# Token-group schedule, input loading order and PE warm-up in a fused ViT tower kernel written in raw Bass

A Trainium2 kernel in raw Bass, reviewed for correctness before it was run.

## The reference

~~~python
import numpy as np
import jax
import jax.numpy as jnp
def _softmax(x, axis=-1):
    return jax.nn.softmax(x, axis=axis)
def _gelu(x):
    return jax.nn.gelu(x, approximate=True)
def _silu(x):
    return jax.nn.silu(x)
def _sigmoid(x):
    return jax.nn.sigmoid(x)
def _layernorm(x, axis=-1, eps=1e-05):
    m = jnp.mean(x, axis=axis, keepdims=True)
    v = jnp.var(x, axis=axis, keepdims=True)
    return (x - m) / jnp.sqrt(v + eps)
def _scatter_add(tgt, idx, src, axis=0):
    return tgt.at[idx].add(src)
def _segment_sum(src, seg, n):
    return jax.ops.segment_sum(src, seg, n)
kernel_name = 'mk_vit_tower_postln_d1_tok_img768_r4_305197'
def setup_inputs(seed: int=0):
    np.random.seed(seed)
    _w = jnp.asarray
    def _rec_inputs():
        import jax
        import jax.numpy as jnp
        _rk = jax.random.key(seed)
        x = -0.000356955 + 1 * jax.random.normal(jax.random.fold_in(_rk, 1), (32, 3, 96, 96), jnp.float32)
        return x
    x = _rec_inputs()
    def _L0_tok_setup():
        import jax, jax.numpy as jnp
        import numpy as np
        PATCH = 16
        EPS = 1e-06
        def _layernorm(x, gamma, beta, eps=EPS):
            mu = jnp.mean(x, axis=-1, keepdims=True)
            var = jnp.var(x, axis=-1, keepdims=True)
            return (x - mu) * jax.lax.rsqrt(var + eps) * gamma + beta
        key = jax.random.key(seed)
        k_x, k_w = jax.random.split(key)
        B, C, H, W = (128, 3, 224, 224)
        patch_dim = C * PATCH * PATCH
        embed_dim = 192
        x = jax.random.normal(k_x, (B, C, H, W), dtype=jnp.float32)
        W_proj = jax.random.normal(k_w, (patch_dim, embed_dim), dtype=jnp.float32) * (1.0 / np.sqrt(patch_dim))
        ln1_g = jnp.ones((patch_dim,), jnp.float32)
        ln1_b = jnp.zeros((patch_dim,), jnp.float32)
        ln2_g = jnp.ones((embed_dim,), jnp.float32)
        ln2_b = jnp.zeros((embed_dim,), jnp.float32)
        return {'x': x, 'W_proj': W_proj, 'ln1_g': ln1_g, 'ln1_b': ln1_b, 'ln2_g': ln2_g, 'ln2_b': ln2_b}
    _L0_tok_all = _L0_tok_setup()
    _L0_tok_in = {k: v for k, v in _L0_tok_all.items() if k in ('W_proj', 'ln1_g', 'ln1_b', 'ln2_g', 'ln2_b')}
    del _L0_tok_all
    def _L0_attn_setup():
        import jax, jax.numpy as jnp
        import numpy as np
        B, N, C, H = (8, 1024, 192, 8)
        key = jax.random.key(seed)
        k1, k2, k3 = jax.random.split(key, 3)
        x = jax.random.normal(k1, (B, N, C), dtype=jnp.float32)
        W_qkv = jax.random.normal(k2, (C, 3 * C), dtype=jnp.float32) * 0.02
        W_proj = jax.random.normal(k3, (C, C), dtype=jnp.float32) * 0.02
        b_proj = jnp.zeros((C,), dtype=jnp.float32)
        temp = jnp.ones((H, 1, 1), dtype=jnp.float32)
        return {'x': x, 'W_qkv': W_qkv, 'W_proj': W_proj, 'b_proj': b_proj, 'temp': temp}
    _L0_attn_all = _L0_attn_setup()
    _L0_attn_in = {k: v for k, v in _L0_attn_all.items() if k in ('W_qkv', 'W_proj', 'b_proj', 'temp')}
    del _L0_attn_all
    def _L0_ffn_setup():
        import jax, jax.numpy as jnp
        import numpy as np
        EPS = 1e-06
        def l2_normalize(x, axis):
            norm = jnp.sqrt(jnp.square(x).sum(axis=axis, keepdims=True))
            return x * (1.0 / (norm + EPS))
        key = jax.random.key(seed)
        ks = jax.random.split(key, 8)
        b, m, d = (32, 256, 192)
        n, p = (8, 4)
        h = d // 8
        X = jax.random.normal(ks[0], (b, m, d), dtype=jnp.float32)
        std_slot = float(np.sqrt(2.0 / (d + n * p)))
        slot_params = jax.random.normal(ks[1], (d, n, p), dtype=jnp.float32) * std_slot
        scale = jnp.ones((), dtype=jnp.float32)
        W_down = jax.random.normal(ks[2], (n, d, h), dtype=jnp.float32) * float(np.sqrt(1.0 / d))
        b_down = jnp.zeros((n, h), dtype=jnp.float32)
        W_up = jax.random.normal(ks[3], (n, h, d), dtype=jnp.float32) * float(np.sqrt(1.0 / h))
        b_up = jnp.zeros((n, d), dtype=jnp.float32)
        return {'X': X, 'slot_params': slot_params, 'scale': scale, 'W_down': W_down, 'b_down': b_down, 'W_up': W_up, 'b_up': b_up}
    _L0_ffn_all = _L0_ffn_setup()
    _L0_ffn_in = {k: v for k, v in _L0_ffn_all.items() if k in ('slot_params', 'scale', 'W_down', 'b_down', 'W_up', 'b_up')}
    del _L0_ffn_all
    return {'x': x, 'L0_tok_W_proj': _L0_tok_in['W_proj'], 'L0_tok_ln1_g': _L0_tok_in['ln1_g'], 'L0_tok_ln1_b': _L0_tok_in['ln1_b'], 'L0_tok_ln2_g': _L0_tok_in['ln2_g'], 'L0_tok_ln2_b': _L0_tok_in['ln2_b'], 'L0_attn_W_qkv': _L0_attn_in['W_qkv'], 'L0_attn_W_proj': _L0_attn_in['W_proj'], 'L0_attn_b_proj': _L0_attn_in['b_proj'], 'L0_attn_temp': _L0_attn_in['temp'], 'L0_ffn_slot_params': _L0_ffn_in['slot_params'], 'L0_ffn_scale': _L0_ffn_in['scale'], 'L0_ffn_W_down': _L0_ffn_in['W_down'], 'L0_ffn_b_down': _L0_ffn_in['b_down'], 'L0_ffn_W_up': _L0_ffn_in['W_up'], 'L0_ffn_b_up': _L0_ffn_in['b_up']}
def reference(x, L0_tok_W_proj, L0_tok_ln1_g, L0_tok_ln1_b, L0_tok_ln2_g, L0_tok_ln2_b, L0_attn_W_qkv, L0_attn_W_proj, L0_attn_b_proj, L0_attn_temp, L0_ffn_slot_params, L0_ffn_scale, L0_ffn_W_down, L0_ffn_b_down, L0_ffn_W_up, L0_ffn_b_up):
    import jax
    import jax.numpy as jnp
    def _L0_tok_ref(x, W_proj, ln1_g, ln1_b, ln2_g, ln2_b):
        import jax, jax.numpy as jnp
        import numpy as np
        PATCH = 16
        EPS = 1e-06
        def _layernorm(x, gamma, beta, eps=EPS):
            mu = jnp.mean(x, axis=-1, keepdims=True)
            var = jnp.var(x, axis=-1, keepdims=True)
            return (x - mu) * jax.lax.rsqrt(var + eps) * gamma + beta
        B, C, H, W = x.shape
        h, w = (H // PATCH, W // PATCH)
        p = x.reshape(B, C, h, PATCH, w, PATCH)
        p = p.transpose(0, 2, 4, 3, 5, 1)
        p = p.reshape(B, h * w, PATCH * PATCH * C)
        p = _layernorm(p, ln1_g, ln1_b)
        y = jnp.einsum('bnd,de->bne', p, W_proj)
        return _layernorm(y, ln2_g, ln2_b)
    def _L0_attn_ref(x, W_qkv, W_proj, b_proj, temp):
        import jax, jax.numpy as jnp
        import numpy as np
        B, N, C, H = (8, 1024, 192, 8)
        b, n, c = x.shape
        h = temp.shape[0]
        d = c // h
        qkv = (x @ W_qkv).reshape(b, n, h, d, 3)
        q, k, v = (qkv[..., 0], qkv[..., 1], qkv[..., 2])
        q = q / jnp.linalg.norm(q, axis=1, keepdims=True)
        k = k / jnp.linalg.norm(k, axis=1, keepdims=True)
        attn = jnp.einsum('bnhd,bnhe->bhde', q, k) * temp
        attn = jax.nn.softmax(attn, axis=-1)
        y = jnp.einsum('bhde,bnhe->bnhd', attn, v).reshape(b, n, c)
        return y @ W_proj + b_proj
    def _L0_ffn_ref(X, slot_params, scale, W_down, b_down, W_up, b_up):
        import jax, jax.numpy as jnp
        import numpy as np
        EPS = 1e-06
        def l2_normalize(x, axis):
            norm = jnp.sqrt(jnp.square(x).sum(axis=axis, keepdims=True))
            return x * (1.0 / (norm + EPS))
        b, m, d = X.shape
        _, n, p = slot_params.shape
        Xn = l2_normalize(X, axis=-1)
        sp = l2_normalize(slot_params, axis=1) * scale
        logits = jnp.einsum('bmd,dnp->bmnp', Xn, sp)
        D = jax.nn.softmax(logits, axis=1)
        C = jax.nn.softmax(logits.reshape(b, m, n * p), axis=2).reshape(b, m, n, p)
        X_tilde = jnp.einsum('bmd,bmnp->bnpd', Xn, D)
        H = jax.nn.gelu(jnp.einsum('bnpd,ndh->bnph', X_tilde, W_down) + b_down[None, :, None, :], approximate=False)
        Y_tilde = jnp.einsum('bnph,nhd->bnpd', H, W_up) + b_up[None, :, None, :]
        Y = jnp.einsum('bnpd,bmnp->bmd', Y_tilde, C)
        return Y
    h = _L0_tok_ref(x, L0_tok_W_proj, L0_tok_ln1_g, L0_tok_ln1_b, L0_tok_ln2_g, L0_tok_ln2_b)
    h = _layernorm(h + _L0_attn_ref(h, L0_attn_W_qkv, L0_attn_W_proj, L0_attn_b_proj, L0_attn_temp), axis=-1)
    h = _layernorm(h + _L0_ffn_ref(h, L0_ffn_slot_params, L0_ffn_scale, L0_ffn_W_down, L0_ffn_b_down, L0_ffn_W_up, L0_ffn_b_up), axis=-1)
    return h
_drawn_inputs = setup_inputs
def setup_inputs(seed=0):
    import zlib
    import numpy as np
    out = dict(_drawn_inputs(seed))
    spreads = {'L0_tok_ln1_g': (1.0, 0.2),
     'L0_tok_ln1_b': (0.0, 0.1),
     'L0_tok_ln2_g': (1.0, 0.2),
     'L0_tok_ln2_b': (0.0, 0.1),
     'L0_attn_b_proj': (0.0, 0.1),
     'L0_attn_temp': (1.0, 0.6),
     'L0_ffn_b_down': (0.0, 0.421),
     'L0_ffn_b_up': (0.0, 0.1)}
    factors = {'L0_attn_W_qkv': 3.573,
     'L0_attn_W_proj': 3.691,
     'L0_ffn_slot_params': 8.0,
     'L0_ffn_W_down': 8.0,
     'L0_ffn_W_up': 3.017}
    for name, (base, spread) in spreads.items():
        noise = np.random.default_rng([zlib.crc32(name.encode()), seed]).standard_normal(out[name].shape)
        drawn = base * np.exp(spread * noise) if base else spread * noise
        out[name] = jnp.asarray(drawn.astype(out[name].dtype))
    for name, factor in factors.items():
        out[name] = (out[name] * factor).astype(out[name].dtype)
    return out
~~~

## The kernel before

This version passed the check below.

Parts that the change does not touch are left out, as marked.

~~~python
from contextlib import ExitStack
import numpy as np
import concourse.bass as bass
from concourse import mybir
F32 = mybir.dt.float32
ACT = mybir.ActivationFunctionType
ALU = mybir.AluOpType
AX = mybir.AxisListType
B, CH, IMG, PATCH = 32, 3, 96, 16
SIDE = IMG // PATCH
TOK = SIDE * SIDE
NTOK = B * TOK
D = 192
HEADS, DH = 8, D // 8
PD = CH * PATCH * PATCH
KC = PD // 128
GI = 3
NG = (B + GI - 1) // GI
F = D // 2
NE, NP = 8, 4
SL = NE * NP
HID = D // 8
HB = ((0, 4), (4, 8), (8, NG))
NEG = -1.0e30
NQN = 2 * GI
NN = NQN + 2 * GI * DH
EPS_TOK, EPS_LN, EPS_L2 = 1e-6, 1e-5, 1e-6
P1 = 3
TOKENS = {0: (3, 4), 1: (5, 6), 2: (7,), 3: (8,), 4: (9,), 5: (10,)}
def late(stage, s, i):
    groups = TOKENS.get(s, ())
    if i < len(groups):
        stage(groups[i])
def turn_step(g):
    return 2 + next((t for t, groups in TOKENS.items() if g in groups), g - P1 - 1)
def turned(s):
    return P1 + sum(len(TOKENS.get(t, ())) for t in range(s - 1))
def at(stage, g, first=0):
    if first <= g < NG:
        stage(g)
def images(g):
    return min(GI, B - g * GI)
def tokens(g):
    return images(g) * TOK
def build(nc, x, x_t, w_tok, ln1_gb, ln2_g, ln2_b, g2col, b2col, w_qk, w_v, w_proj, b_proj, temp, slots, scale,
          w_down, b_down, w_up, b_up, ident_h, imgsel_h, negmask_h, out):
    ctx = ExitStack()
    with ctx:
        def sb(name, shape):
            return ctx.enter_context(nc.sbuf_tensor(name, shape, F32))
        def sem(name):
            return ctx.enter_context(nc.semaphore(name))
        ident = sb("ident", [128, 128])
        imgsel = sb("imgsel", [128, GI])
        negmask = sb("negmask", [128, GI * SL])
        gb1 = sb("gb1", [128, 2, KC])
        gs1 = sb("gs1", [128, KC])
        wt = sb("wt", [128, KC, D])
        wc = sb("wc", [128, KC, D])
        bw = sb("bw", [128, D])
        g2 = sb("g2", [F, 2])
        b2 = sb("b2", [F, 2])
        g2row = sb("g2row", [128, D])
        b2row = sb("b2row", [128, D])
        bprow = sb("bprow", [128, D])
        wqk = sb("wqk", [F, 2, 2, HEADS, DH])
        wv = sb("wv", [F, 2, HEADS, 32])
        wp = sb("wp", [128, 2, D])
        tempc = sb("tempc", [128, 2])
        spraw = sb("spraw", [F, 2, NE, NP])
        spsq = sb("spsq", [F, 2, NE, NP])
        spn = sb("spn", [F, 2, NP])
        spe = sb("spe", [F, 2, NP])
        sp3 = sb("sp3", [F, 2, GI, NE, NP])
        scl = sb("scl", [F, 1])
        wd = sb("wd", [F, 2, NE, HID])
        bd = sb("bd", [128, 2])
        wu = sb("wu", [128, 2, D])
        bu = sb("bu", [GI * SL, D])
        mhalf = sb("mhalf", [128, 1])
        phalf = sb("phalf", [128, 8])
        NB = 4
        xs = sb("xs", [128, NB, PD])
        st1 = sb("st1", [128, 2, 2, 6])
        mv1 = sb("mv1", [128, NG, 2])
        var1 = sb("var1", [128, NG])
        rstd1 = sb("rstd1", [128, NG])
        y1 = sb("y1", [128, NB, D])
        xT = sb("xT", [128, KC * NTOK])
        st2 = sb("st2", [128, 2, 6])
        mv2 = sb("mv2", [128, NG, 2])
        var2 = sb("var2", [128, NG])
        rstd2 = sb("rstd2", [128, NG])
        z = sb("z", [128, NG, D])
        hT = sb("hT", [F, 2, NTOK])
        NK = 3
        qp = sb("qp", [128, NK, HEADS, 32])
        km = sb("km", [128, NK, GI, D])
        sq = sb("sq", [128, 2, 2, HEADS, 32])
        lnn = sb("lnn", [128, 2, NN])
        rn = sb("rn", [128, 2, NN])
        rqt = sb("rqt", [128, 2, 2, GI])
        NS = 4
# ... lines 104 to 109 left out
        NY = 3
# ... lines 111 to 119 left out
        NX = 3
# ... lines 121 to 134 left out
        NQ = 6
# ... lines 136 to 143 left out
        ps = ctx.enter_context(nc.psum_tensor("ps", [128, 8, 512], F32))
        def csp():
            return ps[:, 0, 0:D]
        def bwp():
            return ps[:, 1, 0:D]
        def tokp(g):
            return ps[0:tokens(g), 6 + g % 2 if g < NG - 1 else 7, 0:D]
        def htp(g):
            return ps[0:F, 5, 0:2 * GI * TOK].rearrange("p (f n) -> p f n", f=2)[:, :, 0:tokens(g)]
        def qkp(g):
            return ps[0:tokens(g), 0, 0:2 * D]
        def vp(g):
            return ps[:, 1, 0:2 * GI * TOK].rearrange("p (m n) -> p m n", m=2)[:, :, 0:tokens(g)]
        def nrmp(g):
            return ps[:, 2, 0:NN]
        def nrmq(g):
            return ps[:, 2, 0:NQN].rearrange("p (m i) -> p m i", m=2)
        def nrmk(g):
            return ps[:, 2, NQN:NN].rearrange("p (m i e) -> p m i e", m=2, i=GI)
        def gramp(g):
            return ps[:, 3, 0:2 * GI * DH].rearrange("p (m i e) -> p m i e", m=2, i=GI)[:, :, 0:images(g), :]
        def yp(g):
            return ps[:, 4, 0:2 * GI * (TOK + 1)].rearrange("p (m i n) -> p m i n", m=2, i=GI)
        def prp(g):
            return ps[0:tokens(g), 4, 0:D]
        def xntp(g):
            return ps[0:F, 5, 0:2 * GI * TOK].rearrange("p (f n) -> p f n", f=2)[:, :, 0:tokens(g)]
        def lgp(g):
            return ps[0:tokens(g), 6, 0:images(g) * SL]
        def ltp(g):
            return ps[0:images(g) * SL, 6, 0:tokens(g)]
        def dp(g):
            return ps[0:tokens(g), 7, 0:images(g) * SL]
        def cp(g):
            return ps[0:images(g) * SL, 7, 128:128 + tokens(g)]
        def xtlp(g):
            return ps[0:F, 7, 0:2 * GI * SL].rearrange("p (f s) -> p f s", f=2)[:, :, 0:images(g) * SL]
        def hp(b, ni):
            return ps[:, b % 2, 0:2 * ni * NP].rearrange("p (e i s) -> p e i s", e=2, i=ni)
        def ytp(g):
            return ps[0:images(g) * SL, 2 + g % 2, 0:D]
        def yop(g):
            return ps[0:tokens(g), (4, 1)[g % 2], 0:D]
        x_in = [sem(f"x_in{g}") for g in range(NG)]
        xT_in = [sem(f"xT_in{g}") for g in range(NG)]
        ident_in = sem("ident_in")
        ln1_in = sem("ln1_in")
        wtok_in = [sem(f"wtok_in{i}") for i in range(2)]
        ln2_in = sem("ln2_in")
        wqkv_in = sem("wqkv_in")
        rows_in = sem("rows_in")
        masks_in = sem("masks_in")
        attn_in = sem("attn_in")
        slots_in = sem("slots_in")
        experts_in = sem("experts_in")
        out_done = [sem(f"out_done{i}") for i in range(NQ)]
        cleared = sem("cleared")
        rowsum_ready = sem("rowsum_ready")
        sp_sq = sem("sp_sq")
        sp_sum = sem("sp_sum")
        sp_root = sem("sp_root")
        sp_eps = sem("sp_eps")
        sp_inv = sem("sp_inv")
        sp_scaled = sem("sp_scaled")
        sp_ready = sem("sp_ready")
        gs1_ready = sem("gs1_ready")
        csp_ready = sem("csp_ready")
        wc_ready = sem("wc_ready")
        bwp_ready = sem("bwp_ready")
        bw_ready = sem("bw_ready")
        st1_ready = sem("st1_ready")
        mv1_ready = sem("mv1_ready")
        var1_ready = sem("var1_ready")
        rstd1_ready = sem("rstd1_ready")
        y1_ready = sem("y1_ready")
        tokp_ready = sem("tokp_ready")
        st2_ready = sem("st2_ready")
        mv2_ready = sem("mv2_ready")
        var2_ready = sem("var2_ready")
        rstd2_ready = sem("rstd2_ready")
        n_ready = sem("n_ready")
        htp_ready = sem("htp_ready")
# ... lines 226 to 269 left out
        dm_ready = sem("dm_ready")
        cT_ready = sem("cT_ready")
        xtlp_ready = sem("xtlp_ready")
        xt_ready = sem("xt_ready")
        hp_ready = sem("hp_ready")
        hb_ready = sem("hb_ready")
        ytp_ready = sem("ytp_ready")
        yt_ready = sem("yt_ready")
        yop_ready = sem("yop_ready")
        z2_ready = sem("z2_ready")
        st4_ready = sem("st4_ready")
        mv4_ready = sem("mv4_ready")
        var4_ready = sem("var4_ready")
        rstd4_ready = sem("rstd4_ready")
        sh4_ready = sem("sh4_ready")
        o4_ready = sem("o4_ready")
        block = ctx.enter_context(nc.Block())
        @block.sync
        def _(sp):
            def load_x(g):
                n = tokens(g)
                o = g * GI * TOK * KC
                sp.dma_start(xT[:, o:o + KC * n], x_t[:, o:o + KC * n]).then_inc(xT_in[g], 16)
                if g >= NB:
                    sp.wait_ge(st1_ready, g - NB + 1)
                sp.dma_start(xs[0:n, g % NB, :], x[g * GI * TOK:g * GI * TOK + n, :]).then_inc(x_in[g], 16)
            sp.dma_start(gb1[:, :, :].rearrange("p t k -> p (t k)"), ln1_gb).then_inc(ln1_in, 16)
            for i in range(2):
                k0 = i * KC // 2
                sp.dma_start(wt[:, k0:k0 + KC // 2, :].rearrange("p k e -> p (k e)"),
                             w_tok[:, k0 * D:(k0 + KC // 2) * D]).then_inc(wtok_in[i], 16)
            load_x(0)
            sp.dma_start(ident[:, :], ident_h).then_inc(ident_in, 16)
            load_x(1)
            load_x(2)
            sp.dma_start(g2[:, :], g2col).then_inc(ln2_in, 16)
            sp.dma_start(b2[:, :], b2col).then_inc(ln2_in, 16)
            sp.dma_start(wqk[:, :, :, :, :].rearrange("p f j h d -> p f (j h d)"), w_qk).then_inc(wqkv_in, 16)
            sp.dma_start(wv[:, :, :, :].rearrange("p f h d -> p f (h d)"), w_v).then_inc(wqkv_in, 16)
            load_x(3)
            sp.dma_start(g2row[:, :], ln2_g.partition_broadcast(128)).then_inc(rows_in, 16)
            sp.dma_start(b2row[:, :], ln2_b.partition_broadcast(128)).then_inc(rows_in, 16)
            sp.dma_start(bprow[:, :], b_proj.partition_broadcast(128)).then_inc(rows_in, 16)
            sp.dma_start(imgsel[:, :], imgsel_h).then_inc(masks_in, 16)
            sp.dma_start(negmask[:, :], negmask_h).then_inc(masks_in, 16)
            sp.dma_start(tempc[:, :], temp).then_inc(attn_in, 16)
            sp.dma_start(wp[:, :, :], w_proj).then_inc(attn_in, 16)
            sp.dma_start(spraw[:, :, :, :].rearrange("p f n q -> p f (n q)"),
                         slots.rearrange("(f p) n q -> p f (n q)", f=2)).then_inc(slots_in, 16)
            sp.dma_start(scl[:, :], scale.broadcast_to([F, 1])).then_inc(slots_in, 16)
            for g in range(4, NG):
                load_x(g)
            sp.dma_start(wd[:, :, :, :].rearrange("p f n h -> p f (n h)"), w_down).then_inc(experts_in, 16)
            sp.dma_start(bd[:, :], b_down).then_inc(experts_in, 16)
            sp.dma_start(bu[:, :], b_up).then_inc(experts_in, 16)
            sp.wait_ge(cleared, 6)
            for j in range(4):
                sp.dma_start(wu[32 * j:32 * j + HID, :, :], w_up[j]).then_inc(experts_in, 16)
            ov = out.rearrange("b n d -> (b n) d")
            for g in range(NG):
                sp.wait_ge(o4_ready, g + 1)
                sp.dma_start(ov[g * GI * TOK:g * GI * TOK + tokens(g), :],
                             o4[0:tokens(g), g % NQ, :]).then_inc(out_done[g % NQ], 16)
            for i in range(NQ):
                sp.wait_ge(out_done[i], 16 * len(range(i, NG, NQ)))
        @block.tensor
        def _(pe):
            def column_means():
                pe.wait_ge(gs1_ready, 1)
                for kc in range(KC):
                    if kc % (KC // 2) == 0:
                        pe.wait_ge(wtok_in[kc // (KC // 2)], 16)
                    mm = pe.matmul(csp(), gs1[:, kc:kc + 1].broadcast_to([128, 128]), wt[:, kc, :],
                                   start=kc == 0, stop=kc == KC - 1)
                mm.then_inc(csp_ready, 1)
            def offset():
                for kc in range(KC):
                    mm = pe.matmul(bwp(), gb1[:, 1, kc:kc + 1].broadcast_to([128, 128]), wt[:, kc, :],
                                   start=kc == 0, stop=kc == KC - 1)
                mm.then_inc(bwp_ready, 1)
            def token(g):
                n = tokens(g)
                o = g * GI * TOK * KC
                pe.wait_ge(xT_in[g], 16)
                if g >= 2:
                    pe.wait_ge(y1_ready, g - 1 if g < NG - 1 else g)
                for kc in range(KC):
                    if g == 0:
                        pe.wait_ge(wc_ready, kc + 1)
                    mm = pe.matmul(tokp(g), xT[:, o + kc * n:o + (kc + 1) * n], wc[:, kc, :],
                                   start=kc == 0, stop=kc == KC - 1)
                mm.then_inc(tokp_ready, 1)
            def turn_h(g):
# ... lines 363 to 381 left out
            def norms(g):
# ... lines 383 to 386 left out
                for m in range(2):
                    for j in range(4):
                        pe.matmul(nrmq(g)[32 * j:32 * j + 32, m, 0:ni], sq[0:n, g % 2, 0, 4 * m + j, :],
                                  imgsel[0:n, 0:ni], start=True, stop=True, tile_position=(0, 32 * j))
                for i in range(ni):
                    for j in range(4):
                        mm = pe.matmul(nrmk(g)[32 * j:32 * j + 32, :, i, :],
                                       imgsel[0:n, i:i + 1].broadcast_to([n, 32]),
                                       sq[0:n, g % 2, 1, j::4, 0:DH], start=True, stop=True,
                                       tile_position=(0, 32 * j))
                mm.then_inc(nrmp_ready, 1)
            def gram(g):
# ... lines 399 to 401 left out
                for m in range(2):
                    for j in range(4):
                        h = 4 * m + j
                        mm = pe.matmul(gramp(g)[32 * j:32 * j + 32, m, :, :], qp[0:tokens(g), g % NK, h, :],
                                       km[0:tokens(g), g % NK, 0:images(g), DH * h:DH * h + DH],
                                       start=True, stop=True, tile_position=(0, 32 * j))
                mm.then_inc(gramp_ready, 1)
            def values(g):
                t0 = g * GI * TOK
                if g >= 1:
                    pe.wait_ge(v_ready, g)
                for m in range(2):
                    for f in range(2):
                        mm = pe.matmul(vp(g)[:, m, :], wv[:, f, 4 * m:4 * m + 4, :].rearrange("p h d -> p (h d)"),
                                       hT[:, f, t0:t0 + tokens(g)], start=f == 0, stop=f == 1)
                mm.then_inc(vp_ready, 1)
            def mix(g):
                pe.wait_ge(pc_ready, g + 1)
                pe.wait_ge(v_ready, g + 1)
                if g >= 1:
                    pe.wait_ge(z_ready, g)
                for m in range(2):
                    for i in range(images(g)):
                        for j in range(4):
                            r = slice(32 * j, 32 * j + 32)
                            mm = pe.matmul(yp(g)[r, m, i, :], pc[r, g % 2, GI * m + i, :], vT[r, m, g * GI + i, :],
                                           start=True, stop=True, tile_position=(32 * j, 32 * j))
                mm.then_inc(yp_ready, 1)
            def project(g):
                pe.wait_ge(y_ready, g + 1)
                for m in range(2):
                    mm = pe.matmul(prp(g), yT[:, g % NY, m, 0:images(g), :].rearrange("p i n -> p (i n)"),
                                   wp[:, m, :], start=m == 0, stop=m == 1)
                mm.then_inc(prp_ready, 1)
            def turn_xn(g):
                pe.wait_ge(xn_ready, g + 1)
                pe.wait_ge(hT_ready, turned(g + 4))
                if g >= 1:
                    pe.wait_ge(xnT_ready, g)
                for f in range(2):
                    mm = pe.transpose(xntp(g)[:, f, :], xn[0:tokens(g), g, f * F:(f + 1) * F],
                                      ident[0:tokens(g), 0:tokens(g)])
                mm.then_inc(xntp_ready, 1)
            def logits(g):
                pe.wait_ge(xnT_ready, g + 1)
                if g == 0:
                    pe.wait_ge(sp_ready, 1)
                    pe.wait_ge(y1_ready, NG - 2)
                if g >= 1:
                    pe.wait_ge(eD_ready, g)
                for f in range(2):
                    mm = pe.matmul(lgp(g), xnT[:, g % NX, f, 0:tokens(g)],
                                   sp3[:, f, 0:images(g), :, :].rearrange("p i n q -> p (i n q)"),
# ... lines 455 to 470 left out
            def slot_in(g):
                pe.wait_ge(dm_ready, g + 1)
                pe.wait_ge(cT_ready, g + 1)
                for f in range(2):
                    mm = pe.matmul(xtlp(g)[:, f, :], xn[0:tokens(g), g, f * F:(f + 1) * F],
                                   dm[0:tokens(g), g % NX, 0:images(g) * SL], start=True, stop=True)
                mm.then_inc(xtlp_ready, 1)
            def hidden(b):
# ... lines 479 to 487 left out
                                       tile_position=(0, 32 * j))
                mm.then_inc(hp_ready, 1)
            def slot_out(g):
                i0, ni = g * GI, images(g)
                pe.wait_ge(hb_ready, 1 + sum(g >= e for _, e in HB[:-1]))
                if g >= 2:
                    pe.wait_ge(yt_ready, g - 1)
                for e in range(2):
                    mm = pe.matmul(ytp(g), hb[:, e, i0:i0 + ni, :, :].rearrange("p i n q -> p (i n q)"),
                                   wu[:, e, :], start=e == 0, stop=e == 1)
                mm.then_inc(ytp_ready, 1)
            def combine(g):
                pe.wait_ge(yt_ready, g + 1)
                pe.wait_ge(cT_ready, g + 1)
                if g == 0:
                    pe.wait_ge(z_ready, NG)
                if g == 1:
                    pe.wait_ge(hb_ready, 2)
                if g >= 2:
                    pe.wait_ge(z2_ready, g - 1)
                pe.matmul(yop(g), cT[0:images(g) * SL, g, 0:tokens(g)], yt[0:images(g) * SL, g % NQ, :],
                          start=True, stop=True).then_inc(yop_ready, 1)
            column_means()
            for g in range(P1):
                token(g)
                if g == 0:
                    offset()
                if g == 2:
                    pe.wait_ge(ident_in, 16)
                if g >= 2:
                    turn_h(g - 2)
            pe.wait_ge(wqkv_in, 32)
            pe.wait_ge(masks_in, 32)
            pe.wait_ge(attn_in, 32)
            pe.wait_ge(bw_ready, 1)
            for s in range(17):
                at(values, s - 2)
                at(project, s - 3)
                at(logits, s - 5)
                at(qk, s)
                at(turn_dc, s - 6)
                at(turn_l, s - 5)
                if s < P1 - 1:
                    turn_h(s + 1)
                late(turn_h, s - 2, 0)
                late(token, s, 0)
                at(gram, s - 1)
                at(mix, s - 2)
                late(turn_h, s - 2, 1)
                at(turn_xn, s - 4)
                at(slot_in, s - 6)
                at(norms, s)
                late(token, s, 1)
                if s == NG + 2:
                    pe.wait_ge(experts_in, 16 * (3 + 4))
                    pe.wait_ge(qk_ready, NG)
# ... lines 544 to 558 left out
        def _(dve):
# ... lines 560 to 562 left out
            def token_weights():
                dve.wait_ge(csp_ready, 1)
                for kc in range(KC):
                    dve.scalar_tensor_tensor(wc[:, kc, :], wt[:, kc, :], gb1[:, 0, kc:kc + 1], csp(),
                                             ALU.mult, ALU.subtract).then_inc(wc_ready, 1)
            def token_offset():
                dve.wait_ge(bwp_ready, 1)
                dve.tensor_copy(bw[:, :], bwp()).then_inc(bw_ready, 1)
                dve.wait_ge(bw_ready, 1)
            def x_stats(g):
                n = tokens(g)
                dve.wait_ge(x_in[g], 16)
# ... lines 575 to 578 left out
                ins.then_inc(st1_ready, 1)
            def x_moments(g):
                n = tokens(g)
                dve.wait_ge(st1_ready, g + 1)
# ... lines 583 to 693 left out
                n = tokens(g)
                dve.wait_ge(r3_ready, g + 1)
                dve.tensor_scalar(nrm3[0:n, g:g + 1], r3[0:n, g, 0:1], r3[0:n, g, 1:2], EPS_L2,
                                  ALU.mult, ALU.add).then_inc(nrm3_ready, 1)
            def h1_inverse(g):
                n = tokens(g)
                dve.wait_ge(nrm3_ready, g + 1)
                dve.reciprocal(inv3[0:n, g:g + 1], nrm3[0:n, g:g + 1]).then_inc(inv3_ready, 1)
            def h1(g):
                n = tokens(g)
                dve.wait_ge(r3_ready, g + 1)
                dve.tensor_scalar(z[0:n, g, :], z[0:n, g, :], mv3[0:n, g, 0:1], r3[0:n, g, 0:1],
                                  ALU.subtract, ALU.mult).then_inc(h1_ready, 1)
            def unit_h1(g):
                n = tokens(g)
                dve.wait_ge(h1_ready, g + 1)
                dve.wait_ge(inv3_ready, g + 1)
                dve.tensor_scalar(xn[0:n, g, :], z[0:n, g, :], inv3[0:n, g:g + 1], None,
                                  ALU.mult).then_inc(xn_ready, 1)
            def mask_logits(g):
                n, s = tokens(g), images(g) * SL
                dve.wait_ge(lgp_ready, g + 1)
                if g >= NX:
                    dve.wait_ge(eC_ready, g - NX + 1)
                    dve.wait_ge(ltp_ready, g - NX + 1)
                dve.tensor_tensor(lm[0:n, g % NX, 0:s], lgp(g), negmask[0:n, 0:s], ALU.add).then_inc(lm_ready, 1)
            def max_c(g):
                n, s = tokens(g), images(g) * SL
                if g >= NX:
                    dve.wait_ge(eC_ready, g - NX + 1)
                dve.wait_ge(lm_ready, g + 1)
                dve.tensor_reduce(mC[0:n, g % NX:g % NX + 1], lm[0:n, g % NX, 0:s], AX.X, ALU.max,
                                  negate=True).then_inc(mC_ready, 1)
            def max_d(g):
                s = images(g) * SL
                dve.wait_ge(ltp_ready, g + 1)
                if g >= NX:
                    dve.wait_ge(eD_ready, g - NX + 1)
                dve.tensor_reduce(mD[0:s, g % NX:g % NX + 1], ltp(g), AX.X, ALU.max,
                                  negate=True).then_inc(mD_ready, 1)
            def invert_sums(g):
                n, s = tokens(g), images(g) * SL
                dve.wait_ge(eD_ready, g + 1)
                dve.wait_ge(eC_ready, g + 1)
                dve.reciprocal(rC[0:n, g:g + 1], sC[0:n, g:g + 1])
# ... lines 739 to 769 left out
            def last_moments(g):
                n = tokens(g)
                dve.wait_ge(st4_ready, g + 1)
                dve.bn_aggr(mv4[0:n, g, :], st4[0:n, g % 2, :]).then_inc(mv4_ready, 1)
            def last_shift(g):
                n = tokens(g)
                dve.wait_ge(rstd4_ready, g + 1)
                dve.scalar_tensor_tensor(sh4[0:n, g:g + 1], mv4[0:n, g, 0:1], -1.0, rstd4[0:n, g:g + 1],
                                         ALU.mult, ALU.mult).then_inc(sh4_ready, 1)
            mean_shares()
            token_weights()
            x_stats(0)
            x_moments(0)
            token_offset()
            for s in range(P1):
                at(x_stats, s + 1)
                at(x_moments, s + 1)
                token_out(s)
                token_stats(s)
                at(ln2_norm, s - 1)
                token_moments(s)
            ln2_norm(P1 - 1)
            x_stats(P1 + 1)
            x_moments(P1 + 1)
            for s in range(16):
                if s == 1:
                    slot_sums()
                if s == 3:
                    slot_scale()
                late(x_stats, s + 1, 0)
                at(max_c, s - 5)
                late(token_stats, s - 1, 0)
                at(unit_h1, s - 4)
                at(max_d, s - 5)
                late(token_moments, s - 1, 0)
                at(scales, s - 1)
                late(x_moments, s + 1, 0)
                at(y_sums, s - 2)
                at(scores, s - 1)
                late(token_out, s, 0)
                late(token_stats, s - 1, 1)
                at(y_norm, s - 2)
                at(score_max, s - 1)
                at(invert_sums, s - 5)
                at(score_shift, s - 1)
                late(token_moments, s - 1, 1)
# ... lines 816 to 819 left out
                at(h1_inverse, s - 3)
                late(x_stats, s + 1, 1)
                at(residual, s - 2)
                at(mask_logits, s - 4)
                at(residual_stats, s - 2)
                late(x_moments, s + 1, 1)
                at(take_d, s - 5)
                late(ln2_norm, s - 1, 0)
# ... lines 828 to 839 left out
        def _(act):
# ... lines 841 to 910 left out
                act.wait_ge(xtlp_ready, g + 1)
                act.activation(xt[:, :, i0:i0 + ni, :, :].rearrange("p f i n q -> p f (i n q)"),
                               xtlp(g), ACT.Copy).then_inc(xt_ready, 1)
            def gelu(b):
                i0, i1 = HB[b][0] * GI, min(B, HB[b][1] * GI)
                act.wait_ge(hp_ready, b + 1)
                for n in range(NE):
                    r = slice(32 * (n % 4), 32 * (n % 4) + HID)
                    ins = act.activation(hb[r, n // 4, i0:i1, n, :], hp(b, i1 - i0)[r, n // 4, :, :],
                                         ACT.Gelu, bias=bd[r, n // 4:n // 4 + 1])
                ins.then_inc(hb_ready, 1)
            def last_norm(g):
                n = tokens(g)
                act.wait_ge(sh4_ready, g + 1)
                if g >= NQ:
                    act.wait_ge(out_done[g % NQ], 16 * (g // NQ))
                act.activation(o4[0:n, g % NQ, :], z2[0:n, g % NQ, :], ACT.Identity,
                               bias=sh4[0:n, g:g + 1], scale=rstd4[0:n, g:g + 1]).then_inc(o4_ready, 1)
            act.preload_act_table_set("natural_log_exp_and_others")
            act.wait_ge(ln2_in, 32)
            for g in range(P1 - 2):
                take_h(g)
            act.wait_ge(masks_in, 32)
            act.wait_ge(cleared, 6)
            for s in range(17):
                at(exp_e, s - 2)
                at(take_v, s - 2)
                at(square, s)
                at(take_c, s - 6)
                if s < P1 - 1:
                    take_h(s + 1)
                late(take_h, s - 2, 0)
                at(take_qk, s)
                at(norm_logs, s)
                late(take_h, s - 2, 1)
                at(exp_c, s - 5)
                at(norm_roots, s)
                at(exp_d, s - 5)
                at(take_xn, s - 4)
                at(take_slots, s - 6)
                if s == NG + 4:
                    act.wait_ge(experts_in, 16 * (3 + 4))
                    gelu(0)
            gelu(1)
            gelu(2)
            for g in range(NG):
                last_norm(g)
        @block.gpsimd
        def _(pool):
            pool.memset(mhalf[:, :], -0.5).then_inc(cleared, 1)
            pool.memset(phalf[:, :], 0.5)
            pool.memset(wu[:, :, :], 0.0).then_inc(cleared, 1)
            pool.memset(sq[:, :, :, :, :], 1.0)
            pool.memset(qp[:, :, :, :], 0.0).then_inc(cleared, 1)
            pool.memset(pr[:, :, :, :, :], 0.0).then_inc(cleared, 1)
            pool.memset(vT[:, :, :, TOK:TOK + 1], 1.0).then_inc(cleared, 1)
            pool.memset(hb[:, :, :, :, :], 0.0).then_inc(cleared, 1)
            pool.wait_ge(cleared, 6)
            def ln1_var(g):
                n = tokens(g)
                pool.wait_ge(mv1_ready, g + 1)
                pool.tensor_scalar(var1[0:n, g:g + 1], mv1[0:n, g, 1:2], EPS_TOK, None,
                                   ALU.add).then_inc(var1_ready, 1)
            def ln1_root(g):
                n = tokens(g)
                pool.wait_ge(var1_ready, g + 1)
                pool.tensor_tensor(rstd1[0:n, g:g + 1], var1[0:n, g:g + 1], mhalf[0:n, 0:1],
                                   ALU.pow).then_inc(rstd1_ready, 1)
            def ln2_var(g):
                n = tokens(g)
                pool.wait_ge(mv2_ready, g + 1)
                pool.tensor_scalar(var2[0:n, g:g + 1], mv2[0:n, g, 1:2], EPS_TOK, None,
# ... lines 983 to 1009 left out
                                   ALU.mult).then_inc(pw3_ready, 1)
            def ln3_root(g):
                n = tokens(g)
                pool.wait_ge(pw3_ready, g + 1)
                pool.tensor_tensor(r3[0:n, g, 0:1], pw3[0:n, g, 0:1], mhalf[0:n, 0:1], ALU.pow)
                pool.tensor_tensor(r3[0:n, g, 1:2], pw3[0:n, g, 1:2], phalf[0:n, 0:1],
                                   ALU.pow).then_inc(r3_ready, 1)
            def ln4_root(g):
                n = tokens(g)
                pool.wait_ge(mv4_ready, g + 1)
                pool.tensor_scalar(var4[0:n, g:g + 1], mv4[0:n, g, 1:2], EPS_LN, None,
                                   ALU.add).then_inc(var4_ready, 1)
                pool.wait_ge(var4_ready, g + 1)
                pool.tensor_tensor(rstd4[0:n, g:g + 1], var4[0:n, g:g + 1], mhalf[0:n, 0:1],
                                   ALU.pow).then_inc(rstd4_ready, 1)
            ln1_var(0)
            ln1_root(0)
            for g in range(P1):
                ln1_var(g + 1)
                ln1_root(g + 1)
                ln2_var(g)
                ln2_root(g)
            ln1_var(P1 + 1)
            ln1_root(P1 + 1)
            pool.wait_ge(rows_in, 48)
            pool.tensor_tensor(b2row[:, :], b2row[:, :], bprow[:, :], ALU.add).then_inc(rowsum_ready, 1)
            pool.wait_ge(attn_in, 32)
            pool.wait_ge(rowsum_ready, 1)
            for s in range(16):
                if s == 4:
                    pool.wait_ge(sp_sum, 1)
                    pool.tensor_tensor(spe[:, :, :], spn[:, :, :],
                                       phalf[0:F, :].rearrange("p (f q) -> p f q", f=2), ALU.pow).then_inc(sp_root, 1)
                at(keep_h_offset, s - 5)
                for i in range(2):
                    if s >= 3:
                        late(ln1_var, s - 2, i)
                        late(ln1_root, s - 2, i)
                at(keep_h_gain, s - 2)
                for i in range(2):
                    late(ln2_var, s - 4, i)
                    late(ln2_root, s - 4, i)
                at(q_scale, s - 3)
                at(ln3_var, s - 5)
                at(ln3_root, s - 5)
            for g in range(NG):
                ln4_root(g)
def constants():
    token = np.arange(128) // TOK
    imgsel = (token[:, None] == np.arange(GI)[None, :]).astype(np.float32)
    slot = np.arange(GI * SL) // SL
    negmask = np.where(token[:, None] == slot[None, :], 0.0, NEG).astype(np.float32)
    return {"ident": np.eye(128, dtype=np.float32), "imgsel": imgsel, "negmask": negmask}
def kernel(**inputs):
    import concourse.bacc as _bacc
    from concourse.bass_utils import run_bass_kernel_spmd as _run
    nc = _bacc.Bacc("TRN2", target_bir_lowering=False, num_devices=1)
    arrays, args = {}, []
    w = {k.removeprefix("L0_"): np.asarray(v) for k, v in inputs.items()}
    patches = (w["x"].reshape(B, CH, SIDE, PATCH, SIDE, PATCH).transpose(0, 2, 4, 3, 5, 1)
               .reshape(NTOK, PD))
    arrays["in_x"] = patches
    arrays["in_x_t"] = np.concatenate(
        [patches[g * GI * TOK:g * GI * TOK + tokens(g)].reshape(tokens(g), KC, 128).transpose(2, 1, 0)
         .reshape(128, KC * tokens(g)) for g in range(NG)], axis=1)
    arrays["in_w_tok"] = w["tok_W_proj"].reshape(KC, 128, D).transpose(1, 0, 2).reshape(128, KC * D)
    arrays["in_ln1_gb"] = np.stack([w["tok_ln1_g"], w["tok_ln1_b"]]).reshape(2 * KC, 128).T
    arrays["in_ln2_g"] = w["tok_ln2_g"]
    arrays["in_ln2_b"] = w["tok_ln2_b"]
    arrays["in_g2col"] = w["tok_ln2_g"].reshape(2, F).T
    arrays["in_b2col"] = w["tok_ln2_b"].reshape(2, F).T
    w_qkv = w["attn_W_qkv"].reshape(2, F, HEADS, DH, 3).transpose(1, 0, 4, 2, 3)
    arrays["in_w_qk"] = w_qkv[:, :, 0:2].reshape(F, 2, 2 * D)
    arrays["in_w_v"] = np.pad(w_qkv[:, :, 2], ((0, 0), (0, 0), (0, 0), (0, 32 - DH))).reshape(F, 2, HEADS * 32)
    arrays["in_w_proj"] = np.pad(w["attn_W_proj"].reshape(2, 4, DH, D),
                                 ((0, 0), (0, 0), (0, 32 - DH), (0, 0))).reshape(2, 128, D).transpose(1, 0, 2)
    arrays["in_b_proj"] = w["attn_b_proj"]
    arrays["in_temp"] = np.repeat(w["attn_temp"].reshape(2, 4).T, 32, axis=0)
    arrays["in_slots"] = w["ffn_slot_params"]
    arrays["in_scale"] = w["ffn_scale"].reshape(1, 1)
    arrays["in_w_down"] = w["ffn_W_down"].reshape(NE, 2, F, HID).transpose(2, 1, 0, 3).reshape(F, 2, NE * HID)
    arrays["in_b_down"] = np.pad(w["ffn_b_down"].reshape(2, 4, HID), ((0, 0), (0, 0), (0, 32 - HID))).reshape(2, 128).T
    arrays["in_w_up"] = w["ffn_W_up"].reshape(2, 4, HID, D).transpose(1, 2, 0, 3)
    arrays["in_b_up"] = np.tile(np.repeat(w["ffn_b_up"], NP, axis=0), (GI, 1))
    arrays = {k: np.ascontiguousarray(v) for k, v in arrays.items()}
    for name, a in constants().items():
        arrays[f"const_{name}"] = a
    for name, a in arrays.items():
        args.append(nc.dram_tensor(name, a.shape, mybir.dt.from_np(a.dtype), kind="ExternalInput").ap())
    out = nc.dram_tensor("out_0", (B, TOK, D), F32, kind="ExternalOutput").ap()
# ... lines 1100 to 1103 left out
~~~

## The change

The change aims to shorten the start of the kernel. Groups 4 to 7 move one place later in `TOKENS`, so the prologue carries less work. The loads of groups 4 and 5 are issued ahead of `wp`, `negmask` and the slot parameters, which get semaphores of their own or are waited for only where they are used. The transposed patches are stored group by group, so each load reads one contiguous DRAM block. Nine dummy matmuls on a constant tile `steady` keep the tensor engine busy while the first inputs arrive, so its clock has time to rise.

~~~diff
--- before.py
+++ after.py
@@ -25,9 +25,9 @@
 NQN = 2 * GI
 NN = NQN + 2 * GI * DH
 EPS_TOK, EPS_LN, EPS_L2 = 1e-6, 1e-5, 1e-6
 P1 = 3
-TOKENS = {0: (3, 4), 1: (5, 6), 2: (7,), 3: (8,), 4: (9,), 5: (10,)}
+TOKENS = {0: (3,), 1: (4, 5), 2: (6, 7), 3: (8,), 4: (9,), 5: (10,)}
 def late(stage, s, i):
     groups = TOKENS.get(s, ())
     if i < len(groups):
         stage(groups[i])
@@ -77,8 +77,9 @@
         bd = sb("bd", [128, 2])
         wu = sb("wu", [128, 2, D])
         bu = sb("bu", [GI * SL, D])
         mhalf = sb("mhalf", [128, 1])
+        steady = sb("steady", [128, 128])
         phalf = sb("phalf", [128, 8])
         NB = 4
         xs = sb("xs", [128, NB, PD])
         st1 = sb("st1", [128, 2, 2, 6])
@@ -193,14 +194,17 @@
         wqkv_in = sem("wqkv_in")
         rows_in = sem("rows_in")
         masks_in = sem("masks_in")
         attn_in = sem("attn_in")
+        wp_in = sem("wp_in")
+        negmask_in = sem("negmask_in")
         slots_in = sem("slots_in")
         experts_in = sem("experts_in")
         out_done = [sem(f"out_done{i}") for i in range(NQ)]
         cleared = sem("cleared")
         rowsum_ready = sem("rowsum_ready")
         sp_sq = sem("sp_sq")
+        steady_set = sem("steady_set")
         sp_sum = sem("sp_sum")
         sp_root = sem("sp_root")
         sp_eps = sem("sp_eps")
         sp_inv = sem("sp_inv")
@@ -288,9 +292,10 @@
         def _(sp):
             def load_x(g):
                 n = tokens(g)
                 o = g * GI * TOK * KC
-                sp.dma_start(xT[:, o:o + KC * n], x_t[:, o:o + KC * n]).then_inc(xT_in[g], 16)
+                sp.dma_start(xT[:, o:o + KC * n],
+                             x_t[128 * o:128 * (o + KC * n)].rearrange("(p c) -> p c", p=128)).then_inc(xT_in[g], 16)
                 if g >= NB:
                     sp.wait_ge(st1_ready, g - NB + 1)
                 sp.dma_start(xs[0:n, g % NB, :], x[g * GI * TOK:g * GI * TOK + n, :]).then_inc(x_in[g], 16)
             sp.dma_start(gb1[:, :, :].rearrange("p t k -> p (t k)"), ln1_gb).then_inc(ln1_in, 16)
@@ -310,15 +315,17 @@
             sp.dma_start(g2row[:, :], ln2_g.partition_broadcast(128)).then_inc(rows_in, 16)
             sp.dma_start(b2row[:, :], ln2_b.partition_broadcast(128)).then_inc(rows_in, 16)
             sp.dma_start(bprow[:, :], b_proj.partition_broadcast(128)).then_inc(rows_in, 16)
             sp.dma_start(imgsel[:, :], imgsel_h).then_inc(masks_in, 16)
-            sp.dma_start(negmask[:, :], negmask_h).then_inc(masks_in, 16)
             sp.dma_start(tempc[:, :], temp).then_inc(attn_in, 16)
-            sp.dma_start(wp[:, :, :], w_proj).then_inc(attn_in, 16)
+            load_x(4)
+            load_x(5)
+            sp.dma_start(wp[:, :, :], w_proj).then_inc(wp_in, 16)
+            sp.dma_start(negmask[:, :], negmask_h).then_inc(negmask_in, 16)
             sp.dma_start(spraw[:, :, :, :].rearrange("p f n q -> p f (n q)"),
                          slots.rearrange("(f p) n q -> p f (n q)", f=2)).then_inc(slots_in, 16)
             sp.dma_start(scl[:, :], scale.broadcast_to([F, 1])).then_inc(slots_in, 16)
-            for g in range(4, NG):
+            for g in range(6, NG):
                 load_x(g)
             sp.dma_start(wd[:, :, :, :].rearrange("p f n h -> p f (n h)"), w_down).then_inc(experts_in, 16)
             sp.dma_start(bd[:, :], b_down).then_inc(experts_in, 16)
             sp.dma_start(bu[:, :], b_up).then_inc(experts_in, 16)
@@ -333,8 +340,11 @@
             for i in range(NQ):
                 sp.wait_ge(out_done[i], 16 * len(range(i, NG, NQ)))
         @block.tensor
         def _(pe):
+            def keep_busy(count, bank):
+                for _ in range(count):
+                    pe.matmul(ps[:, bank, 0:128], steady[:, :], steady[:, :], start=True, stop=True)
             def column_means():
                 pe.wait_ge(gs1_ready, 1)
                 for kc in range(KC):
                     if kc % (KC // 2) == 0:
@@ -428,8 +438,10 @@
                                            start=True, stop=True, tile_position=(32 * j, 32 * j))
                 mm.then_inc(yp_ready, 1)
             def project(g):
                 pe.wait_ge(y_ready, g + 1)
+                if g == 0:
+                    pe.wait_ge(wp_in, 16)
                 for m in range(2):
                     mm = pe.matmul(prp(g), yT[:, g % NY, m, 0:images(g), :].rearrange("p i n -> p (i n)"),
                                    wp[:, m, :], start=m == 0, stop=m == 1)
                 mm.then_inc(prp_ready, 1)
@@ -506,8 +518,10 @@
                 if g >= 2:
                     pe.wait_ge(z2_ready, g - 1)
                 pe.matmul(yop(g), cT[0:images(g) * SL, g, 0:tokens(g)], yt[0:images(g) * SL, g % NQ, :],
                           start=True, stop=True).then_inc(yop_ready, 1)
+            pe.wait_ge(steady_set, 1)
+            keep_busy(9, 3)
             column_means()
             for g in range(P1):
                 token(g)
                 if g == 0:
@@ -516,10 +530,10 @@
                     pe.wait_ge(ident_in, 16)
                 if g >= 2:
                     turn_h(g - 2)
             pe.wait_ge(wqkv_in, 32)
-            pe.wait_ge(masks_in, 32)
-            pe.wait_ge(attn_in, 32)
+            pe.wait_ge(masks_in, 16)
+            pe.wait_ge(attn_in, 16)
             pe.wait_ge(bw_ready, 1)
             for s in range(17):
                 at(values, s - 2)
                 at(project, s - 3)
@@ -712,8 +726,10 @@
                                   ALU.mult).then_inc(xn_ready, 1)
             def mask_logits(g):
                 n, s = tokens(g), images(g) * SL
                 dve.wait_ge(lgp_ready, g + 1)
+                if g == 0:
+                    dve.wait_ge(negmask_in, 16)
                 if g >= NX:
                     dve.wait_ge(eC_ready, g - NX + 1)
                     dve.wait_ge(ltp_ready, g - NX + 1)
                 dve.tensor_tensor(lm[0:n, g % NX, 0:s], lgp(g), negmask[0:n, 0:s], ALU.add).then_inc(lm_ready, 1)
@@ -788,10 +804,8 @@
                 token_stats(s)
                 at(ln2_norm, s - 1)
                 token_moments(s)
             ln2_norm(P1 - 1)
-            x_stats(P1 + 1)
-            x_moments(P1 + 1)
             for s in range(16):
                 if s == 1:
                     slot_sums()
                 if s == 3:
@@ -929,9 +943,9 @@
             act.preload_act_table_set("natural_log_exp_and_others")
             act.wait_ge(ln2_in, 32)
             for g in range(P1 - 2):
                 take_h(g)
-            act.wait_ge(masks_in, 32)
+            act.wait_ge(masks_in, 16)
             act.wait_ge(cleared, 6)
             for s in range(17):
                 at(exp_e, s - 2)
                 at(take_v, s - 2)
@@ -956,8 +970,9 @@
             for g in range(NG):
                 last_norm(g)
         @block.gpsimd
         def _(pool):
+            pool.memset(steady[:, :], 1.0).then_inc(steady_set, 1)
             pool.memset(mhalf[:, :], -0.5).then_inc(cleared, 1)
             pool.memset(phalf[:, :], 0.5)
             pool.memset(wu[:, :, :], 0.0).then_inc(cleared, 1)
             pool.memset(sq[:, :, :, :, :], 1.0)
@@ -1028,13 +1043,11 @@
                 ln1_var(g + 1)
                 ln1_root(g + 1)
                 ln2_var(g)
                 ln2_root(g)
-            ln1_var(P1 + 1)
-            ln1_root(P1 + 1)
             pool.wait_ge(rows_in, 48)
             pool.tensor_tensor(b2row[:, :], b2row[:, :], bprow[:, :], ALU.add).then_inc(rowsum_ready, 1)
-            pool.wait_ge(attn_in, 32)
+            pool.wait_ge(attn_in, 16)
             pool.wait_ge(rowsum_ready, 1)
             for s in range(16):
                 if s == 4:
                     pool.wait_ge(sp_sum, 1)
@@ -1070,9 +1083,9 @@
                .reshape(NTOK, PD))
     arrays["in_x"] = patches
     arrays["in_x_t"] = np.concatenate(
         [patches[g * GI * TOK:g * GI * TOK + tokens(g)].reshape(tokens(g), KC, 128).transpose(2, 1, 0)
-         .reshape(128, KC * tokens(g)) for g in range(NG)], axis=1)
+         .reshape(128 * KC * tokens(g)) for g in range(NG)])
     arrays["in_w_tok"] = w["tok_W_proj"].reshape(KC, 128, D).transpose(1, 0, 2).reshape(128, KC * D)
     arrays["in_ln1_gb"] = np.stack([w["tok_ln1_g"], w["tok_ln1_b"]]).reshape(2 * KC, 128).T
     arrays["in_ln2_g"] = w["tok_ln2_g"]
     arrays["in_ln2_b"] = w["tok_ln2_b"]
~~~

## The check

The check is the build for the chip, then a run in the instruction-level simulator with its race detector on. The run must end, and the outputs must be finite and agree with the reference within bounds. The ways it can end:

A. it passes
B. a data race: two accesses to the same memory (SBUF, PSUM or DRAM) that nothing orders, a PSUM bank conflict among them
C. a semaphore race: a wait that different increments can meet, or an increment or clear that is not ordered with a wait and can change what the wait sees
D. deadlock or hang: instructions wait on each other for ever, whether the build finds the cycle, the simulator stops, or the run times out
E. NaN or inf turns up in an output or on the way
F. wrong values: finite, but they differ from the reference by more than the check allows
G. a read of memory that was never written or still holds another tile's data, or an access out of bounds
H. the build refuses the kernel: no space, an operand or instruction that the hardware rules do not allow, or a check of the builder such as low-precision accumulation
I. the chip stops the program with an error

## The review, before the run

**Schedule, PE against ACT (highest risk).** `TOKENS[2]` grows from `(7,)` to `(6, 7)`. `late(turn_h, s - 2, ...)` and `late(take_h, s - 2, ...)` therefore handle two groups at s = 4. Before, two-group steps were turned only at s = 2 and s = 3, when `at(turn_xn, s - 4)` was still inactive. At s = 4 `turn_xn(0)` runs for the first time.

`turn_xn(0)` executes `pe.wait_ge(hT_ready, turned(g + 4))`. `turned(4)` is 3 + 1 + 2 + 2 = 8, so groups 0 to 7 must all have been copied to `hT`.

ACT takes group 0 before its loop, 1 at s = 0, 2 at s = 1, 3 at s = 2, 4 and 5 at s = 3, and 6 and 7 at s = 4. Within s = 4 its order is `late(take_h, s - 2, 0)` (group 6), `at(take_qk, s)`, `at(norm_logs, s)`, `late(take_h, s - 2, 1)` (group 7). When ACT reaches `norm_logs(4)`, `hT_ready` is 7.

`norm_logs(4)` takes logarithms of the sums that PE's `norms(4)` writes to bank 2. Its body is hidden, but it must wait for `nrmp_ready` to reach 5. PE's order at s = 4 is `late(turn_h, s - 2, 1)`, `at(turn_xn, s - 4)`, `at(slot_in, s - 6)`, `at(norms, s)`.

The cycle is: PE `turn_xn(0)` needs `take_h(7)`; ACT runs `take_h(7)` only after `norm_logs(4)`; that needs `norms(4)`; PE issues `norms(4)` only after `turn_xn(0)`. Both queues are in order, so neither can step round it. The old table also gave `turned(4) = 8`, but group 7 was then in slot 0, ahead of `norm_logs(4)`. This pair of orders deserves the least trust.

**DVE and Pool with the new table.** `x_stats` runs 0 to 3 in the prologue, 4 and 5 at s = 0, 6 and 7 at s = 1, then 8, 9, 10. No group is lost or repeated by removing `x_stats(P1 + 1)`. Pool does `ln1` for 4 and 5 at its s = 3 and for 6 and 7 at its s = 4. `mv1` of 7 precedes `ln2_norm(3)` on DVE, so Pool's step 4 closes no cycle. `y1` reuse holds: `token_out(7)` at s = 2 follows `ln2_norm(3)` at s = 1.

**tokp banks.** `token(7)` waits for `y1_ready` 6, which `token_out(5)` supplies in DVE step 1. Groups 8 to 10 keep their steps, so the handover of bank 6 to `logits` and of bank 7 to `turn_dc` is unchanged.

**Split semaphores.** `masks_in` and `attn_in` now each receive one DMA, and the visible waits are lowered to 16. `wp` is guarded in `project(0)` by `wp_in`, and `negmask` in `mask_logits(0)` by `negmask_in`. A leftover wait for 32 in hidden code would hang as well, but none is visible.

**Sync queue.** `load_x(4)` and `load_x(5)` wait for `st1_ready` 1 and 2. DVE supplies both in its prologue without `wp`, `negmask` or slots. Safe.

**x_t layout.** Group g starts at 128 * o with o = 648 * g and holds (p, kc, token) in order. `rearrange("(p c) -> p c", p=128)` matches `xT[:, o + kc * n ...]`. The last group ends at column 6480 + 432 = 6912. Safe.

**Warm-up.** `steady` is written by Pool before `steady_set`, and PE waits for it. Bank 3 has no other user until `gram(0)`, which starts fresh with `start=True`. The repeated writes are all PE writes in program order, which the Trainium skill's PSUM page says land in issue order. The tile costs 512 bytes per partition, and three more semaphores are added; neither looks near a limit.

**Numerics.** The real arithmetic is unchanged.

Chances: A 4%, B 2%, C 1%, D 89%, E 0.5%, F 1%, G 1%, H 1%, I 0.5%.

Forecast: D.

## The result

The version deadlocked.

~~~text
DeadlockException: Deadlock detected!
simulate(): machine quiescent with 9 timeline(s) still parked — deadlock:
  core 0 I-107: parked on SemWait { wait: SyncWait { sync_type: semaphore, id: 227, ant_name: Some("o4_ready"), wait_mode: sem_ge_imm, wait_value: Some(1), wait_reg: None }, receive_overhead_ns: 0 }
  core 0 I-1705: parked on SemWait { wait: SyncWait { sync_type: semaphore, id: 183, ant_name: Some("pr_ready"), wait_mode: sem_ge_imm, wait_value: Some(4), wait_reg: None }, receive_overhead_ns: 11 }
  core 0 I-2455: parked on SemWait { wait: SyncWait { sync_type: semaphore, id: 174, ant_name: Some("nrmp_ready"), wait_mode: sem_ge_imm, wait_value: Some(5), wait_reg: None }, receive_overhead_ns: 4 }
  core 0 I-2937: parked on SemWait { wait: SyncWait { sync_type: semaphore, id: 176, ant_name: Some("rn_ready"), wait_mode: sem_ge_imm, wait_value: Some(5), wait_reg: None }, receive_overhead_ns: 8 }
  core 0 I-529: parked on DeviceAcquire { device: Engine { engine: PE, component: WAIT_STAGE }, role: OTHER, parts: DeviceParts { mask: 65535, mode: 0 } }
  core 0 I-529: parked on SemWait { wait: SyncWait { sync_type: semaphore, id: 168, ant_name: Some("hT_ready"), wait_mode: sem_ge_imm, wait_value: Some(8), wait_reg: None }, receive_overhead_ns: 29 }
  core 0 I-530: parked on DeviceAcquire { device: Engine { engine: PE, component: WAIT_STAGE }, role: OTHER, parts: DeviceParts { mask: 65535, mode: 0 } }
  core 0 I-532: parked on DeviceAcquire { device: Engine { engine: PE, component: WAIT_STAGE }, role: OTHER, parts: DeviceParts { mask: 65535, mode: 0 } }
  Core 0: ACT waits for PE, PE waits for ACT.
  Core 0: ACT is stuck at I-2455 (EventSemaphore, just before kernel.py:895): nrmp_ready (Sem174) is 4 and must be >= 5. PE I-552 (Matmult, kernel.py:403) would add 1, but comes 22 instructions after I-529, where PE is stuck; 6 more instructions would add to it.
  Core 0: PE is stuck at I-529 (Matmult, kernel.py:454): hT_ready (Sem168) is 7 and must be >= 8. ACT I-2459 (Activation, kernel.py:859) would add 1, but comes 3 instructions after I-2455, where ACT is stuck; 3 more instructions would add to it.
  Core 0: SP is stuck at I-107 (DMACopy, kernel.py:338): o4_ready (Sem227) is 0 and must be >= 1. ACT I-2766 (Activation, kernel.py:941) would add 1, but comes 208 instructions after I-2455, where ACT is stuck; 10 more instructions would add to it.
[cut]
~~~

## The repair

A later version passed the same check. Against the failing version:

~~~diff
--- before.py
+++ after.py
@@ -949,20 +949,20 @@
             for s in range(17):
                 at(exp_e, s - 2)
                 at(take_v, s - 2)
                 at(square, s)
                 at(take_c, s - 6)
                 if s < P1 - 1:
                     take_h(s + 1)
                 late(take_h, s - 2, 0)
                 at(take_qk, s)
+                late(take_h, s - 2, 1)
                 at(norm_logs, s)
-                late(take_h, s - 2, 1)
                 at(exp_c, s - 5)
                 at(norm_roots, s)
                 at(exp_d, s - 5)
                 at(take_xn, s - 4)
                 at(take_slots, s - 6)
                 if s == NG + 4:
                     act.wait_ge(experts_in, 16 * (3 + 4))
                     gelu(0)
             gelu(1)
~~~

## Why

The fault comes from the new table read against the fixed issue order of two engines. The table line is `TOKENS = {0: (3,), 1: (4, 5), 2: (6, 7), 3: (8,), 4: (9,), 5: (10,)}`. `turn_h` and `take_h` are called with `s - 2`, so at s = 4 both engines now handle two groups, 6 in slot 0 and 7 in slot 1. The old table gave s = 4 only group 7, in slot 0.

PE order at s = 4, shortened:

- `late(turn_h, s - 2, 0)`: group 6
- `late(turn_h, s - 2, 1)`: group 7
- `at(turn_xn, s - 4)`: `turn_xn(0)`, its first run
- `at(norms, s)`: `norms(4)`

ACT order at s = 4, shortened:

- `late(take_h, s - 2, 0)`: group 6
- `at(take_qk, s)`
- `at(norm_logs, s)`: `norm_logs(4)`
- `late(take_h, s - 2, 1)`: group 7

`turn_xn(0)` executes `pe.wait_ge(hT_ready, turned(g + 4))`. `turned(4)` is 3 + 1 + 2 + 2 = 8. Each `take_h` accounts for one increment. ACT has taken groups 0 to 6 when it reaches `norm_logs(4)`, so the value is 7. `norm_logs(4)` needs `nrmp_ready` at 5, and PE has finished `norms(0)` to `norms(3)`, so that value is 4.

PE thus stands at `turn_xn(0)` waiting for ACT's `take_h(7)`, which lies behind `norm_logs(4)`. ACT stands at `norm_logs(4)` waiting for PE's `norms(4)`, which lies behind `turn_xn(0)`. The tool gives the same two numbers: "hT_ready (Sem168) is 7 and must be >= 8" and "nrmp_ready (Sem174) is 4 and must be >= 5". It places each missing increment after the other engine's stopping point. Its remainders fit 11 groups: three more instructions for `hT_ready` (groups 8 to 10) and six for `nrmp_ready` (groups 5 to 10).

The old table also asked for 8 here, 3 + 2 + 2 + 1. But group 7 was then in slot 0, ahead of `norm_logs(4)`. Its two-group steps were turned at s = 2 and s = 3, before `turn_xn` begins.

The repair moves one line, `late(take_h, s - 2, 1)`, above `at(norm_logs, s)`. `take_h(7)` then no longer depends on `norms(4)`. It needs the transposes of `turn_h(7)`, which PE issues before `turn_xn(0)`. `hT_ready` reaches 8, PE goes on to `norms(4)`, and ACT goes on to `norm_logs(4)`. This is a cure: the cycle is gone and no wait was dropped or lowered. The wait itself has a purpose, because `htp` and `xntp` both lie in PSUM bank 5. The move also brings `take_h(5)` forward at s = 3, which this fault did not require.

The repair touches nothing else, and the later version passed. The split semaphores, the flat `x_t`, the early `load_x(4)` and `load_x(5)`, and the warm-up matmuls are therefore not part of this failure.

The SP wait on `o4_ready` is a consequence: the tool puts that increment 208 instructions behind ACT's stopping point. The shown text does not name the engines of I-1705 (`pr_ready`) and I-2937 (`rn_ready`). The body of `norm_logs` is left out; the tool's ACT line stands in for it. Whether putting `norms` ahead of `turn_xn` on PE would also do is not run.

## On a chip

It would very likely hang on a chip as well: the Trainium skill's architecture overview gives each engine its own instruction stream, synchronised only through semaphores, and its page on debugging hangs lists an unsatisfiable set of semaphore waits as a cause of kernel hangs. The cycle follows from the code's order and counts, not from simulated timing. No run on a chip is shown.

## The review in hindsight

The forecast was right, and it named the exact cycle and both wait targets, 8 and 5, that the tool later printed; it also gave the 7 at which `hT_ready` stops, but not the 4 of `nrmp_ready`. The step that decided it was asking what the new second group at s = 4 meets there: "Before, two-group steps were turned only at s = 2 and s = 3, when `at(turn_xn, s - 4)` was still inactive." Comparing only the totals would have missed the fault, since `turned(4)` is 8 under both tables. Writing out the slot order on ACT beside the order on PE showed it.

One link was inferred. The review said of `norm_logs` that "Its body is hidden, but it must wait for `nrmp_ready` to reach 5". It marked this as an inference, and the run confirmed it. The places it closed as safe (semaphore splits, `x_t` layout, sync queue, warm-up) are consistent with the later version, which kept them and passed.

## What to carry to other kernels

When a schedule table changes, replay the issue order of every engine for each step whose entries changed, in number or in slot. A wait's target can stay the same while its last increment moves behind another wait in the producer's queue. Check in particular a step where a second slot becomes active together with a stage that was not active in the earlier two-slot steps. To break such a cycle, check whether the producer can move ahead of the wait that blocks it without closing another cycle, and keep every wait that orders accesses to shared memory, such as a PSUM bank used by two stages.
